# A change to a kernel

A Trainium2 kernel in Tile for eight cores. Each change is traced through the code before it is run; then its result is given, and at the end why.

## The inputs

From the reference program:

~~~python
kernel_name = 'mk_prb_d1_jaxref_r4_b561d4'
_drawn_inputs = setup_float32
def setup_float32(seed: int=0):
    np.random.seed(seed)
    _w = jnp.asarray
    def _L0_attn_setup():
        import jax, jax.numpy as jnp
        import numpy as np
        D_MODEL = 512
        NUM_HEADS = 16
        DK = D_MODEL // NUM_HEADS
        key = jax.random.key(0)
        kx, kq, kk, kv, ko = jax.random.split(key, 5)
        s = 1.0 / np.sqrt(D_MODEL)
        return {'x': jax.random.normal(kx, (4, 512, D_MODEL), dtype=jnp.float32), 'Wq': jax.random.normal(kq, (D_MODEL, D_MODEL), dtype=jnp.float32) * s, 'Wk': jax.random.normal(kk, (D_MODEL, D_MODEL), dtype=jnp.float32) * s, 'Wv': jax.random.normal(kv, (D_MODEL, D_MODEL), dtype=jnp.float32) * s, 'Wo': jax.random.normal(ko, (D_MODEL, D_MODEL), dtype=jnp.float32) * s}
    _L0_attn_in = _L0_attn_setup()
    def _L0_ffn_setup():
        import jax, jax.numpy as jnp
        import numpy as np
        B, S, H, I = (1, 64, 512, 1536)
        def _quantized_matmul(x, w, scale):
            wq = w.astype(jnp.float8_e4m3fn).astype(x.dtype)
            y = jnp.einsum('bsi,io->bso', x, wq)
            return y * scale
        key = jax.random.key(0)
        ks = jax.random.split(key, 7)
        return {'x': jax.random.normal(ks[0], (B, S, H), dtype=jnp.float32), 'gate_w': jax.random.normal(ks[1], (H, I), dtype=jnp.float32) * 0.02, 'up_w': jax.random.normal(ks[2], (H, I), dtype=jnp.float32) * 0.02, 'down_w': jax.random.normal(ks[3], (I, H), dtype=jnp.float32) * 0.02, 'gate_scale': jax.random.uniform(ks[4], (I,), dtype=jnp.float32, minval=0.5, maxval=1.5), 'up_scale': jax.random.uniform(ks[5], (I,), dtype=jnp.float32, minval=0.5, maxval=1.5), 'down_scale': jax.random.uniform(ks[6], (H,), dtype=jnp.float32, minval=0.5, maxval=1.5)}
    _L0_ffn_in = _L0_ffn_setup()
    _d = {'L0_attn_x': _L0_attn_in['x'], 'L0_attn_Wq': _L0_attn_in['Wq'], 'L0_attn_Wk': _L0_attn_in['Wk'], 'L0_attn_Wv': _L0_attn_in['Wv'], 'L0_attn_Wo': _L0_attn_in['Wo'], 'L0_ffn_gate_w': _L0_ffn_in['gate_w'], 'L0_ffn_up_w': _L0_ffn_in['up_w'], 'L0_ffn_down_w': _L0_ffn_in['down_w'], 'L0_ffn_gate_scale': _L0_ffn_in['gate_scale'], 'L0_ffn_up_scale': _L0_ffn_in['up_scale'], 'L0_ffn_down_scale': _L0_ffn_in['down_scale']}
    _x0 = _d['L0_attn_x']
    _d['L0_attn_x'] = jax.random.normal(jax.random.fold_in(jax.random.key(0), 1), (4, 1024, 512), dtype=_x0.dtype)
    del _x0
    return _d
def setup_float32(seed=0):
    import zlib
    import numpy as np
    out = dict(_drawn_inputs(seed))
    spreads = {}
    factors = {}
    for name, (base, spread) in spreads.items():
        noise = np.random.default_rng([zlib.crc32(name.encode()), seed]).standard_normal(out[name].shape)
        drawn = base * np.exp(spread * noise) if base else spread * noise
        out[name] = jnp.asarray(drawn.astype(out[name].dtype))
    for name, factor in factors.items():
        out[name] = (out[name] * factor).astype(out[name].dtype)
    return out
def setup_inputs():
    return {k: jnp.asarray(v).astype(jnp.bfloat16) for k, v in setup_float32(0).items()}
~~~

## The kernel

This version passes the check below.

~~~python
import contextlib
from concourse import mybir
import concourse.bass as bass
from concourse.masks import make_identity
from concourse.libnrt import PhysicalAddress, get_dma_mask_from_physical, logical_to_physical_core_id
BF = mybir.dt.bfloat16
F32 = mybir.dt.float32
I16 = mybir.dt.int16
I32 = mybir.dt.int32
AX = mybir.AxisListType
ALU = mybir.AluOpType
ACT = mybir.ActivationFunctionType
GROUPS = [list(range(8))]
def input_shard_spec():
    return {
        "L0_attn_x": (("core_a", "core_b"), None, None),
        "L0_attn_Wq": ("hbm", None),
        "L0_attn_Wk": ("hbm", None),
        "L0_attn_Wv": ("hbm", None),
        "L0_attn_Wo": (("core_a", "core_b", "hbm"), None),
        "L0_ffn_gate_w": (("core_a", "core_b"), "hbm"),
        "L0_ffn_up_w": (("core_a", "core_b"), "hbm"),
        "L0_ffn_down_w": (("core_a", "core_b"), "hbm"),
        "L0_ffn_gate_scale": ("hbm",),
        "L0_ffn_up_scale": ("hbm",),
        "L0_ffn_down_scale": ("hbm",),
    }
FULL = {0: [[(0, 0, 0, 512)], [(1, 128, 0, 384), (3, 384, 384, 128)]],
        1: [[(k, 0, 0, 512)] for k in range(5)] + [[(5, 128, 0, 384), (7, 384, 384, 128)]]}
def rounds_of(c):
    own = [[(g, *e) for e in rnd] for g in range(2) for rnd in FULL[c]]
    both = [[(g, 4 * c + 2, 256, 256 * g, 256) for g in range(2)]]
    at = len(own) if c == 0 else len(FULL[c])
    return own[:at] + both + own[at:]
def phys_of(arm, r):
    return logical_to_physical_core_id(arm.logical - arm.logical % 8 + r, arm.node_id_4, trn_type="TRN2")
def route(arm, src, dst):
    return get_dma_mask_from_physical(phys_of(arm, src), phys_of(arm, dst))
def ones_in(mask):
    return bin(mask).count("1")
def kernel(tc, ins, outs):
    with tc.manual_schedule(engines=None):
        kernel_body(tc, ins, outs)
def kernel_body(tc, ins, outs):
    nc = tc.nc
    x = ins["L0_attn_x"]
    out = outs[0]
    with contextlib.ExitStack() as st:
        sb = st.enter_context(tc.tile_pool(name="sb", bufs=1))
        work = st.enter_context(tc.tile_pool(name="work", bufs=3))
        ppool = st.enter_context(tc.tile_pool(name="pp", bufs=10))
        ps = st.enter_context(tc.tile_pool(name="ps", bufs=4, space=bass.MemoryType.PSUM))
        pss = st.enter_context(tc.tile_pool(name="pss", bufs=1, space=bass.MemoryType.PSUM))
        qpool = st.enter_context(tc.tile_pool(name="qpool", bufs=1))
        early_st = contextlib.ExitStack()
        early = early_st.enter_context(tc.tile_pool(name="early", bufs=1))
        x_sb = sb.tile([128, 8, 512], BF, name="x_sb")
        wnat = {n: early.tile([128, 2, 512], BF, name=n + "n") for n in ("Wq", "Wk", "Wv")}
        def loadx(eng, t, n):
            eng.dma_start(out=x_sb[:, t:t + n, :],
                          in_=x[0, 128 * t:128 * (t + n), :].rearrange("(t p) d -> p t d", p=128))
        def loadw(eng, n):
            eng.dma_start(out=wnat[n][:], in_=ins["L0_attn_" + n][:, :].rearrange("(t p) d -> p t d", p=128))
        loadx(nc.sync, 0, 1)
        loadx(nc.scalar, 1, 1)
        loadx(nc.sync, 2, 1)
        loadx(nc.scalar, 3, 1)
        loadw(nc.sync, "Wq")
        loadw(nc.scalar, "Wk")
        gl = early.tile([128, 768], BF, name="gl")
        ul = early.tile([128, 768], BF, name="ul")
        dl = qpool.tile([128, 3, 256], BF, name="dl")
        gsb = early.tile([128, 768], BF, name="gsb")
        usb = early.tile([128, 768], BF, name="usb")
        dsb = qpool.tile([128, 256], BF, name="dsb")
        won = early.tile([64, 512], BF, name="won")
        loadx(nc.sync, 4, 2)
        loadx(nc.scalar, 6, 2)
        loadw(nc.sync, "Wv")
        nc.sync.dma_start(out=gl[:], in_=ins["L0_ffn_gate_w"][:, :])
        nc.sync.dma_start(out=gsb[:], in_=ins["L0_ffn_gate_scale"][:].partition_broadcast(128))
        nc.sync.dma_start(out=ul[:], in_=ins["L0_ffn_up_w"][:, :])
        nc.sync.dma_start(out=usb[:], in_=ins["L0_ffn_up_scale"][:].partition_broadcast(128))
        nc.sync.dma_start(out=dl[:], in_=ins["L0_ffn_down_w"][:, :].rearrange("(a p) d -> p a d", p=128))
        nc.sync.dma_start(out=dsb[:], in_=ins["L0_ffn_down_scale"][:].partition_broadcast(128))
        ident = sb.tile([128, 128], BF, name="ident")
        make_identity(nc, ident[:])
        mhalf = sb.tile([128, 1], F32, name="mhalf")
        nc.gpsimd.memset(mhalf[:], -0.5)
        warm = sb.tile([128, 1], F32, name="warm")
        nc.scalar.activation(out=warm[:], in_=mhalf[:], func=ACT.Exp)
        V = sb.tile([128, 8, 8, 33], BF, name="V")
        nc.gpsimd.memset(V[:, :, :, 32:33], 1.0)
        pid = nc.partition_id()
        h = pid % 2
        nc.sync.dma_start(out=won[:], in_=ins["L0_attn_Wo"][:, :])
        gq = sb.tile([128, 768], BF, name="gq")
        uq = sb.tile([128, 768], BF, name="uq")
        dq = sb.tile([128, 1024], BF, name="dq")
        gw = sb.tile([128, 8, 768], BF, name="gw")
        uw = sb.tile([128, 8, 768], BF, name="uw")
        dw = sb.tile([128, 8, 1024], BF, name="dw")
        snd = [sb.tile([128, 2, 256], BF, name=f"snd{i}") for i in range(2)]
        attT = [sb.tile([128, 2, 2, 256], BF, name=f"attT{i}") for i in range(2)]
        osb = [sb.tile([128, 512], BF, name=f"osb{j}") for j in range(4)]
        og = [sb.tile([128, 7, 512], BF, name=f"og{j}") for j in range(4)]
        shared = [t[:] for t in (gw, uw, dw, *attT, *og)]
        cc = st.enter_context(tc.collective(replica_groups=GROUPS, shared_outs=shared, sems=15))
        def bcast(dst, src, k):
            cc.remote_dma_broadcast_einops(dst, src, remote_sem=cc.sems[k], repeat="R p f -> S p R f")
            cc.wait_inc(cc.sems[k], 16, acquire=[dst])
        def send(arm, dst_ap, src_ap, k, dst):
            me = arm.logical % 8
            pa = PhysicalAddress.from_phys(phys_of(arm, dst))
            cc.remote_dma(dst_ap, src_ap, remote_sem=cc.sems[k], pid=pa.pnc, routing_id=pa.rid,
                          dma_engine_mask=route(arm, me, dst))
        def evac(dst, src, eng):
            if eng == "v":
                nc.vector.tensor_copy(dst, src)
            else:
                nc.scalar.copy(dst, src)
        wT = {n: sb.tile([128, 4, 256], BF, name=n + "T") for n in wnat}
        def transpose4(dst, src, eng):
            p = ps.tile([128, 4, 128], BF, name="tp", tag="ps")
            for k in range(4):
                nc.tensor.transpose(p[:, k, :], src[:, 128 * k:128 * k + 128], ident[:])
            evac(dst, p[:], eng)
        def transpose_w(n, o, eng):
            transpose4(wT[n][:, :, 128 * o:128 * o + 128], wnat[n][:, o, :], eng)
        def transpose_wo(eng):
            p = ps.tile([128, 4, 64], BF, name="tpo", tag="ps")
            for k in range(4):
                nc.tensor.transpose(p[:, k, :], won[:, 128 * k:128 * k + 128], ident[0:64, 0:64])
            evac(dq[:, 768:1024].rearrange("p (k o) -> p k o", k=4), p[:], eng)
        xnT = sb.tile([128, 4, 1024], BF, name="xnT")
        xown = sb.tile([128, 4, 4, 128], BF, name="xown")
        mvs, rss, xns = {}, {}, {}
        s6s, ves = {}, {}
        def ln_stats(t):
            s6s[t] = work.tile([128, 6], F32, name="s6")
            nc.vector.bn_stats(s6s[t][:], x_sb[:, t, :])
        def ln_aggr(t):
            mvs[t] = work.tile([128, 2], F32, name="mv", bufs=4)
            nc.vector.bn_aggr(mvs[t][:], s6s[t][:])
        def ln_rstd(t):
            ve = work.tile([128, 1], F32, name="ve")
            nc.vector.tensor_scalar(ve[:], mvs[t][:, 1:2], 1e-5, None, op0=ALU.add)
            rss[t] = work.tile([128, 1], F32, name="rs", bufs=4)
            nc.gpsimd.tensor_tensor(rss[t][:], ve[:], mhalf[:], op=ALU.pow)
        def ln_norm(t):
            xns[t] = early.tile([128, 512], BF, name="xn", bufs=6)
            nc.vector.tensor_scalar(xns[t][:], x_sb[:, t, :], mvs[t][:, 0:1], rss[t][:], op0=ALU.subtract, op1=ALU.mult)
        def ln_t(t, eng):
            transpose4(xnT[:, :, 128 * t:128 * t + 128], xns[t][:], eng)
        QTT = sb.tile([128, 2048], BF, name="QTT")
        KTT = sb.tile([128, 2048], BF, name="KTT")
        QT = [QTT[:, 0:1024], QTT[:, 1024:2048]]
        KT = [KTT[:, 0:1024], KTT[:, 1024:2048]]
        def qk(n, dst, g, lo, w, eng):
            p = ps.tile([128, 512], F32, name="mm", tag="ps")
            for k in range(4):
                nc.tensor.matmul(p[:, 0:w], lhsT=wT[n][:, k, 128 * g:128 * g + 128], rhs=xnT[:, k, lo:lo + w],
                                 start=(k == 0), stop=(k == 3))
            evac(dst[g][:, lo:lo + w], p[:, 0:w], eng)
        def vproj(t, eng):
            p = ps.tile([128, 256], F32, name="mmv", tag="ps")
            for k in range(4):
                nc.tensor.matmul(p[:], lhsT=xnT[:, k, 128 * t:128 * t + 128], rhs=wT["Wv"][:, k, :],
                                 start=(k == 0), stop=(k == 3))
            evac(V[:, t, :, 0:32], p[:].rearrange("p (h d) -> p h d", h=8), eng)
        MAGIC = float(1.5 * 2.0 ** 20)
        qtmp = {}
        def quant_a(src, nm):
            e = qpool.tile([128, 768], I16, name="qe")
            nc.vector.tensor_scalar(e[:], src.bitcast(I16), 0x7F80, None, op0=ALU.bitwise_and)
            qtmp[nm] = e2 = qpool.tile([128, 768], BF, name="qe2", bufs=2)
            nc.vector.tensor_scalar(e2[:], e[:].bitcast(BF), 2.0 ** -6, MAGIC, op0=ALU.max, op1=ALU.mult)
        def quant_b1(src, nm, eng):
            qtmp[nm, "t"] = t = qpool.tile([128, 768], F32, name="qt")
            eng.tensor_tensor(t[:], src, qtmp[nm][:], op=ALU.add)
        def quant_b2(nm, eng):
            t = qtmp[nm, "t"]
            qtmp[nm, "r"] = r = qpool.tile([128, 768], BF, name="qr", bufs=2)
            eng.tensor_tensor(r[:], t[:], qtmp[nm][:], op=ALU.subtract)
        def quant_c(dst, scale, nm):
            r = qtmp[nm, "r"]
            rv = r[:].rearrange("p (a c) -> p a c", a=3) if nm == "d" else r[:]
            nc.vector.tensor_tensor(dst, rv, scale, op=ALU.mult)
        Pt = {}
        def score_round(c, rnd):
            s = pss.tile([128, 4, 512], F32, name="sc")
            for (g, kt, qo, po, w) in rnd:
                for hh in range(4):
                    r = slice(32 * hh, 32 * hh + 32)
                    nc.tensor.matmul(s[:, hh, po:po + w], lhsT=KT[g][r, 128 * kt:128 * kt + 128],
                                     rhs=QT[g][r, 512 * c + qo:512 * c + qo + w], start=True, stop=True)
            pt = ppool.tile([128, 4, 512], BF, name="pt")
            nc.scalar.activation(out=pt[:], in_=s[:], func=ACT.Exp, scale=float(32 ** -0.5))
            for (g, kt, qo, po, w) in rnd:
                if kt >= 4 * c:
                    nc.gpsimd.affine_select(out=pt[:, :, po:po + 128], in_=pt[:, :, po:po + 128],
                                            pattern=[[0, 4], [1, 128]], compare_op=ALU.is_ge, fill=0.0,
                                            base=0, channel_multiplier=-1)
                Pt[g, c, kt] = (pt, po - qo)
        RC = sb.tile([128, 2, 8, 4, 1], F32, name="RC")
        an = sb.tile([128, 8, 2, 4, 32], BF, name="an")
        anf = an[:].rearrange("p t g h d -> p (t g h) d")
        def av(g, t0):
            c = t0 // 4
            p = ps.tile([128, 2, 4, 33], F32, name="av", tag="ps")
            for b in range(2):
                t = t0 + b
                for hh in range(4):
                    for kt in range(t + 1):
                        pt, d = Pt[g, c, kt]
                        q0 = 128 * (t - 4 * c) + d
                        nc.tensor.matmul(p[:, b, hh, :], lhsT=pt[:, hh, q0:q0 + 128], rhs=V[:, kt, 4 * g + hh, :],
                                         start=(kt == 0), stop=(kt == t))
            rc = RC[:, g, t0:t0 + 2]
            nc.vector.reciprocal(rc, p[:, :, :, 32:33])
            nc.vector.tensor_tensor(an[:, t0:t0 + 2, g], p[:, :, :, 0:32], rc.to_broadcast([128, 2, 4, 32]), op=ALU.mult)
        onec = sb.tile([128, 1], BF, name="onec")
        nc.gpsimd.memset(onec[:], 1.0)
        N_SUMS = 128 * 64
        def check_sums():
            rc = RC[:].rearrange("p g t h o -> p (g t h o)")
            lo = work.tile([128, 64], F32, name="lo")
            nc.vector.tensor_scalar(lo[:], rc, 1e-30, None, op0=ALU.is_ge)
            ok = work.tile([128, 64], BF, name="ok")
            nc.vector.scalar_tensor_tensor(ok[:], rc, 1e20, lo[:], op0=ALU.is_le, op1=ALU.mult)
            return ok
        def count_sums(ok, p):
            nc.tensor.matmul(p, lhsT=onec[:], rhs=ok[:], start=True, stop=True)
            cnt = work.tile([1, 1], I32, name="cnti")
            with nc.allow_low_precision("a count below 2**14"):
                nc.vector.tensor_reduce(cnt[:], p, axis=AX.X, op=ALU.add)
            return cnt
        def attention_true_max():
            sc = float(32 ** -0.5)
            ki = ppool.tile([128, 1024], I32, name="ki", tag="pt")
            nc.gpsimd.iota(ki[:], pattern=[[1, 1024]], base=0, channel_multiplier=-1)
            kp = ppool.tile([128, 1024], F32, name="kp", tag="pt")
            nc.vector.tensor_copy(kp[:], ki[:])
            with tc.For_i(0, 2, 1, hint_engines=()) as g:
                first = work.tile([128, 1], F32, name="first")
                nc.vector.memset(first[:], 0.0)
                with tc.For_i(0, 8, 1, hint_engines=()) as t:
                    pen = ppool.tile([128, 1024], F32, name="pen", tag="pt")
                    nc.vector.tensor_scalar(pen[:], kp[:], first[:], -3.0e38, op0=ALU.is_gt, op1=ALU.mult)
                    nc.vector.tensor_scalar(first[:], first[:], 128.0, None, op0=ALU.add)
                    for hh in range(4):
                        r = slice(32 * hh, 32 * hh + 32)
                        s = pss.tile([128, 4, 512], F32, name="sc")
                        sp = s[:, 0:2, :].rearrange("p a b -> p (a b)")
                        qkh = ppool.tile([32, 1152], BF, name="qkh", tag="pt")
                        nc.vector.tensor_copy(qkh[:, 0:128], QTT[r, bass.ds(g * 1024 + t * 128, 128)])
                        nc.vector.tensor_copy(qkh[:, 128:1152], KTT[r, bass.ds(g * 1024, 1024)])
                        for c in range(2):
                            nc.tensor.matmul(s[:, c, :], lhsT=qkh[:, 0:128], rhs=qkh[:, 128 + 512 * c:640 + 512 * c],
                                             start=True, stop=True)
                        sf = ppool.tile([128, 1024], F32, name="sf", tag="pt")
                        nc.vector.tensor_tensor(sf[:], sp, pen[:], op=ALU.add)
                        nb = work.tile([128, 1], F32, name="nb")
                        nc.vector.tensor_reduce(nb[:], sf[:], axis=AX.X, op=ALU.max)
                        nc.vector.tensor_scalar(nb[:], nb[:], -sc, None, op0=ALU.mult)
                        pr = ppool.tile([128, 1024], BF, name="pr", tag="pt")
                        nc.scalar.activation(out=pr[:], in_=sf[:], func=ACT.Exp, scale=sc, bias=nb[:])
                        tp = s[:, 2, :].bitcast(BF).rearrange("p (a b) -> p a b", a=8)
                        for kt in range(8):
                            nc.tensor.transpose(tp[:, kt, :], pr[:, 128 * kt:128 * kt + 128], ident[:])
                        prT = ppool.tile([128, 8, 128], BF, name="prT", tag="pt")
                        nc.vector.tensor_copy(prT[:], tp)
                        pa = s[:, 3, 0:33]
                        for kt in range(8):
                            nc.tensor.matmul(pa.unsqueeze(1), lhsT=prT[:, kt, :], rhs=V[:, kt, bass.ds(g * 4 + hh, 1), :],
                                             start=(kt == 0), stop=(kt == 7))
                        rc = work.tile([128, 1], F32, name="rc1")
                        nc.vector.reciprocal(rc[:], pa[:, 32:33])
                        nc.vector.tensor_scalar(anf[:, bass.ds(t * 8 + g * 4 + hh, 1), :], pa[:, 0:32].unsqueeze(1), rc[:], None,
                                                op0=ALU.mult)
        def turn(big):
            pvs = []
            for i in range(2):
                p = big[:, i, :].bitcast(BF).rearrange("p (j b g q) -> p j b g q", j=2, b=2, g=2)
                for a in range(8):
                    j, b, g = 2 * i + a // 4, a // 2 % 2, a % 2
                    nc.tensor.transpose(p[:, a // 4, b, g, :], an[:, 2 * j + b, g].rearrange("p h d -> p (h d)"), ident[:])
                pvs.append(p.rearrange("p j b g q -> p j b (g q)"))
            return pvs
        def stage(pvs):
            for i in range(2):
                nc.vector.tensor_copy(snd[i][:].unsqueeze(2), pvs[i][:, :, bass.ds(1 - h, 1), :])
            for i in range(2):
                nc.scalar.copy(attT[i][:, :, bass.ds(h, 1), :], pvs[i][:, :, bass.ds(h, 1), :])
        def exchange_send(js):
            for arm in tc.SwitchCoreId([mybir.EngineType.Pool], n=256):
                me = arm.logical % 8
                for j in js:
                    send(arm, attT[j // 2][:, j % 2, me % 2, :], snd[j // 2][:, j % 2, :], 3 + j, me ^ 1)
                for j in js:
                    cc.wait_inc(cc.sems[3 + j], ones_in(route(arm, me ^ 1, me)), acquire=[attT[j // 2][:, j % 2, 1 - me % 2, :]])
        gwv = gw[:].rearrange("p (k s) c -> p k s c", k=4)
        uwv = uw[:].rearrange("p (k s) c -> p k s c", k=4)
        dwv = dw[:, :, 0:768].rearrange("p (r s) (a c) -> p r a s c", r=4, a=3)
        wov = dw[:, :, 768:1024].rearrange("p r (k o) -> p k r o", k=4)
        xo = xown[:].rearrange("p k j t -> p k (j t)")
        hT = []
        pgs = {}
        def take_own(k):
            nc.vector.tensor_copy(xown[:, k].unsqueeze(2),
                                  xnT[:, k, :].rearrange("p (j s t) -> p j s t", j=4, s=2)[:, :, bass.ds(h, 1), :])
        held = []
        def ffn_gate(m, hold=False):
            hf, cc0 = m // 6, (m % 6) * 128
            pgs[m] = pg = ps.tile([128, 512], F32, name="mmg", tag="ps")
            for k in range(4):
                nc.tensor.matmul(pg[:], lhsT=gwv[:, k, hf, cc0:cc0 + 128], rhs=xo[:, k, :], start=(k == 0), stop=(k == 3))
            th = work.tile([128, 512], F32, name="th", bufs=2)
            nc.scalar.activation(out=th[:], in_=pg[:], func=ACT.Tanh, scale=0.5)
            def rest():
                sg = pgs[m] = work.tile([128, 512], F32, name="sg", bufs=2)
                nc.vector.scalar_tensor_tensor(sg[:], th[:], 1.0, pg[:], op0=ALU.add, op1=ALU.mult)
            held.append(rest) if hold else rest()
        def ffn_up(m, hold=False):
            hf, cc0 = m // 6, (m % 6) * 128
            pu = ps.tile([128, 512], F32, name="mmu", tag="ps")
            for k in range(4):
                nc.tensor.matmul(pu[:], lhsT=uwv[:, k, hf, cc0:cc0 + 128], rhs=xo[:, k, :], start=(k == 0), stop=(k == 3))
            def rest():
                nc.vector.scalar_tensor_tensor(hT[m][:], pgs[m][:], 0.5, pu[:], op0=ALU.mult, op1=ALU.mult)
            held.append(rest) if hold else rest()
        def final_ffn(j, lo, w, ms=range(12), p=None):
            if p is None:
                p = ps.tile([128, 512], F32, name="mmo", tag="ps")
            pv = p[:, 0:w] if w < 512 else p[:].rearrange("p (s c) -> p s c", s=2)
            for m in ms:
                rhs = dwv[:, m // 3, m % 3, lo // 256, lo % 256:lo % 256 + w] if w < 512 else dwv[:, m // 3, m % 3, :, :]
                nc.tensor.matmul(pv, lhsT=hT[m][:, 128 * j:128 * j + 128], rhs=rhs, start=(m == 0), stop=False)
            return p
        def final_attn(p, j, lo, w):
            for k in range(4):
                nc.tensor.matmul(p[:, 0:w].rearrange("p (r o) -> p r o", o=64),
                                 lhsT=attT[j // 2][:, j % 2, k // 2, 128 * (k % 2):128 * (k % 2) + 128],
                                 rhs=wov[:, k, lo // 64:(lo + w) // 64, :],
                                 start=False, stop=(k == 3))
            nc.vector.tensor_tensor(osb[j][:, lo:lo + w].unsqueeze(1), p[:, 0:w].unsqueeze(1),
                                    x_sb[:, bass.ds(2 * j + h, 1), lo:lo + w], op=ALU.add)
        def out_send(j, lo, w, k):
            ov = out[:, 256 * j:256 * j + 256, lo:lo + w].rearrange("b (s p) d -> p b s d", p=128)
            hi = lo + w
            for arm in tc.SwitchCoreId([mybir.EngineType.Pool, mybir.EngineType.SP, mybir.EngineType.Activation], n=256):
                me = arm.logical % 8
                if me:
                    send(arm, og[j][:, me - 1, lo:hi], osb[j][:, lo:hi], k, 0)
                else:
                    cc.wait_entry_barrier(synchronizes=[])
                    cc.wait_inc(cc.sems[k], sum(ones_in(route(arm, r, 0)) for r in range(1, 8)), acquire=[og[j][:, :, lo:hi]])
                    nc.sync.dma_start(out=out[0, 256 * j:256 * j + 128, lo:hi], in_=osb[j][:, lo:hi])
                    nc.sync.dma_start(out=ov[:, 1:4, 0, :], in_=og[j][:, 1:7:2, lo:hi])
                    nc.scalar.dma_start(out=ov[:, :, 1, :], in_=og[j][:, 0:7:2, lo:hi])
        warm_ps = pss.tile([128, 4, 512], F32, name="sc")
        wv_ = warm_ps[:].rearrange("p a b -> p (a b)").bitcast(BF)
        def spin(n):
            for i in range(n):
                nc.tensor.transpose(wv_[:, 128 * (i % 8):128 * (i % 8) + 128], ident[:], ident[:])
        spin(32)
        ln_stats(0)
        ln_stats(1)
        ln_aggr(0)
        ln_stats(2)
        ln_rstd(0)
        ln_aggr(1)
        ln_rstd(1)
        ln_stats(3)
        ln_norm(0)
        ln_aggr(2)
        ln_norm(1)
        ln_rstd(2)
        ln_aggr(3)
        ln_rstd(3)
        transpose_w("Wq", 0, "s")
        spin(8)
        transpose_w("Wk", 0, "s")
        spin(4)
        ln_t(0, "s")
        transpose_w("Wq", 1, "v")
        ln_t(1, "s")
        spin(4)
        ln_norm(2)
        ln_norm(3)
        ln_t(2, "s")
        transpose_w("Wk", 1, "v")
        qk("Wq", QT, 0, 0, 256, "s")
        ln_t(3, "v")
        ln_stats(4)
        ln_aggr(4)
        ln_rstd(4)
        qk("Wk", KT, 0, 0, 256, "s")
        transpose_w("Wv", 0, "s")
        quant_a(gl[:], "g")
        qk("Wq", QT, 0, 256, 256, "s")
        qk("Wk", KT, 0, 256, 256, "s")
        transpose_w("Wv", 1, "v")
        NPS, NP = 4, 10
        SEM = 0.12
        clk = {"pe": 10.0, "s": 10.1, "v": 11.3, "p": 7.4}
        slots = [0.0] * NPS
        slot_i = [0]
        psl = [0.0] * NP
        done = {("q", 0, 0): 10.2, ("k", 0, 0): 10.2, "wq1": 7.0, "wk1": 8.2, "ga": 10.2, ("st", 4): 9.9, "wv0": 9.9, "wv1": 11.4}
        INF = 1e9
        BIAS = {"v": 0.0, "s": 0.0}
        def dep(needs):
            return max([0.0] + [done.get(n, INF) for n in needs])
        class U:
            def __init__(self, name, fn, pe, ev, needs=(), after=0.0):
                self.name, self.fn, self.pe, self.ev, self.needs, self.after = name, fn, pe, ev, needs, after
            def start(self):
                return max(clk["pe"], dep(self.needs), slots[slot_i[0] % NPS], self.after)
            def emit(self):
                s0 = self.start()
                end = clk["pe"] = s0 + self.pe
                eng = min(self.ev, key=lambda e: max(clk[e], end + SEM) + self.ev[e] + BIAS[e])
                self.fn(eng)
                fin = clk[eng] = max(clk[eng], end + SEM) + self.ev[eng]
                slots[slot_i[0] % NPS] = fin + SEM
                slot_i[0] += 1
                done[self.name] = fin + SEM
        class Gate(U):
            def emit(self):
                s0 = self.start()
                end = clk["pe"] = s0 + self.pe
                self.fn("s")
                clk["s"] = max(clk["s"], end + SEM) + 0.48
                fin = clk["v"] = max(clk["v"], clk["s"] + SEM) + 0.6
                slots[slot_i[0] % NPS] = fin + SEM
                slot_i[0] += 1
                done[self.name] = end
                done[self.name + ("sg",)] = fin
        class Round:
            def __init__(self, c, rnd, i):
                self.c, self.rnd, self.i = c, rnd, i
                self.gs = {e[0] for e in rnd}
            def start(self):
                need = [(n, g, self.c) for n in "qk" for g in self.gs]
                return max(clk["pe"], dep(need), done.get("sc", 0.0), psl[self.i % NP])
            def emit(self):
                end = clk["pe"] = self.start() + 0.47
                score_round(self.c, self.rnd)
                fin = clk["s"] = max(clk["s"], end + SEM) + 1.76
                done["sc"] = fin + SEM
                psl[self.i % NP] = INF
                users[self.i % NP] = {(g, self.c) for g in self.gs}
                for (g, kt, qo, po, w) in self.rnd:
                    if kt >= 4 * self.c:
                        fin = clk["p"] = max(clk["p"], fin + SEM) + 0.58
                    done["p", g, self.c, kt] = fin + SEM
        users = {}
        class AV(U):
            def emit(self):
                U.emit(self)
                _, g, t0 = self.name
                if t0 % 4 == 2:
                    for i, left in users.items():
                        if (g, t0 // 4) in left:
                            left.discard((g, t0 // 4))
                            if not left:
                                psl[i] = clk["pe"] + SEM
        class B:
            def __init__(self, name, fn, eng, cost, needs=(), delay=0.0):
                self.name, self.fn, self.eng, self.cost, self.needs, self.delay = name, fn, eng, cost, needs, delay
            def start(self):
                return max(clk[self.eng], dep(self.needs))
            def emit(self):
                fin = clk[self.eng] = self.start() + self.cost
                self.fn()
                done[self.name] = fin + SEM + self.delay
        V512, V512F = {"v": 0.33, "s": 0.48}, {"v": 0.6, "s": 0.48}
        rounds = [Round(c, rnd, i) for i, (c, rnd) in enumerate((c, rnd) for c in range(2) for rnd in rounds_of(c))]
        qu = lambda n, dst, g, c: U((n[1], g, c), lambda e: qk(n, dst, g, 512 * c, 512, e), 1.05, V512F,
                                    [("x", t) for t in range(4 * c, 4 * c + 4)] + (["wq1", "wk1"] if g else []))
        for t in range(4):
            done["x", t] = 9.0
        lnt = lambda t: U(("x", t), lambda e: ln_t(t, e), 0.27, V512, [("n", t)])
        vp = lambda t: U(("v", t), lambda e: vproj(t, e), 0.54, {"v": 0.33, "s": 0.32}, ["wv0", "wv1", ("x", t)])
        avu = lambda g, t0: AV(("av", g, t0), lambda e: av(g, t0), 0.1 * (2 * t0 + 3) + 0.1, {"v": 0.65},
                               [("p", g, t0 // 4, kt) for kt in range(t0 + 2)] + [("v", kt) for kt in range(t0 + 2)])
        units = [qu("Wq", QT, 1, 0), qu("Wk", KT, 1, 0)]
        units += [vp(t) for t in range(4)]
        units += [lnt(t) for t in range(4, 8)]
        units += [qu("Wq", QT, 0, 1), qu("Wk", KT, 0, 1)]
        units += [qu("Wq", QT, 1, 1), qu("Wk", KT, 1, 1)]
        units += [avu(g, t0) for g in range(2) for t0 in (0, 2)]
        units += [vp(t) for t in range(4, 8)]
        units += [U("wo", transpose_wo, 0.15, {"v": 0.2, "s": 0.35}, after=19.0)]
        units += [avu(g, t0) for g in range(2) for t0 in (4, 6)]
        for m in range(12):
            units.append(Gate(("fg", m), lambda e, m=m: ffn_gate(m, hold[0]), 1.05, None, ["gw", "xo"] + [("fu", m - 2)] * (m > 1) + ["att"] * (m > 9)))
            units.append(U(("fu", m), lambda e, m=m: ffn_up(m, hold[0]), 1.05, {"v": 0.6}, ["uw", "late", ("fg", m)]))
        dlf = dl[:].rearrange("p a c -> p (a c)")
        dqv = dq[:, 0:768].rearrange("p (a c) -> p a c", a=3)
        dscale = dsb[:].unsqueeze(1).to_broadcast([128, 3, 256])
        def stats(t):
            ln_stats(t)
            ln_aggr(t)
            ln_rstd(t)
        st_ = lambda t: B(("st", t), lambda: stats(t), "v", 1.0, delay=0.75)
        nm_ = lambda t: B(("n", t), lambda: ln_norm(t), "v", 0.33, [("st", t)])
        bg = [st_(5), nm_(4), st_(6), nm_(5), st_(7), nm_(6), nm_(7),
              B("gb1", lambda: quant_b1(gl[:], "g", nc.gpsimd), "p", 1.7, ["ga"]),
              B("gb", lambda: quant_b2("g", nc.gpsimd), "p", 1.7, ["gb1"]),
              B("ua", lambda: quant_a(ul[:], "u"), "v", 0.8),
              B("gc", lambda: (quant_c(gq[:], gsb[:], "g"), bcast(gw[:], gq[:], 0)), "v", 0.47, ["gb"]),
              B("ub1", lambda: quant_b1(ul[:], "u", nc.gpsimd), "p", 1.7, ["ua", "gb"]),
              B("ub", lambda: quant_b2("u", nc.vector), "v", 1.0, ["ub1", "gc"]),
              B("uc", lambda: (quant_c(uq[:], usb[:], "u"), bcast(uw[:], uq[:], 1)), "v", 0.47, ["ub"]),
               B("xo", lambda: [take_own(k) for k in range(4)], "v", 0.8, [("x", t) for t in range(4, 8)]),
               B("da", lambda: quant_a(dlf, "d"), "v", 0.7, ["xo", "uc", ("fu", 1)]),
               B("db", lambda: (quant_b1(dlf, "d", nc.vector), quant_b2("d", nc.vector)), "v", 1.9, ["da"]),
               B("dc", lambda: (quant_c(dqv, dscale, "d"), bcast(dw[:], dq[:], 2)), "v", 0.47, ["db", "wo"])]
        def open_late():
            nonlocal late
            early_st.close()
            late = st.enter_context(tc.tile_pool(name="late", bufs=1, reuse_waits="tile"))
            hT.extend(late.tile([128, 512], BF, name=f"hT{m}") for m in range(12))
        late = None
        bg.append(B("late", open_late, "p", 0.0, ["uc", "wv0", "wv1", "wo"] + [("x", t) for t in range(4, 8)]))
        ln = [b for b in bg if b.name[0] in ("st", "n")]
        bgs = [ln, [b for b in bg if b.eng == "v" and b not in ln], [b for b in bg if b.eng == "p"]]
        def attention_left():
            return rounds or any(u.name[0] == "av" for u in units)
        hold = [False]
        def tail_steps():
            ok = check_sums()
            hold[0] = True
            yield
            big = pss.tile([128, 4, 512], F32, name="sc")
            pvs = turn(big)
            cnt = count_sums(ok, big[0:1, 3, 0:64])
            yield
            yield
            hold[0] = False
            n_ok = nc.values_load(cnt[:], min_val=0, max_val=N_SUMS)
            stage(pvs)
            with tc.If(n_ok < N_SUMS):
                attention_true_max()
                stage(turn(pss.tile([128, 4, 512], F32, name="sc")))
            exchange_send([0, 1, 2, 3])
            for fn in held:
                fn()
            yield
        steps = tail_steps()
        while rounds or units or any(bgs):
            if not attention_left():
                done["att"] = 0.0
                next(steps, None)
            if "gc" in done and "gw" not in done:
                done["gw"] = done["gc"] + 6.0
            if "uc" in done and "uw" not in done:
                done["uw"] = max(done["uc"] + 6.0, done["gw"] + 4.5)
            pick = None
            if rounds and rounds[0].start() <= clk["pe"] + 0.3:
                pick = rounds[0]
            else:
                cands = [u for u in units if u.start() < INF] + rounds[:1]
                cands = [u for u in cands if u.start() < INF]
                soon = [u for u in cands if u.start() <= clk["pe"] + 0.05]
                pick = soon[0] if soon else min(cands, key=lambda u: u.start(), default=None)
            t_pick = pick.start() if pick else INF
            ready = [b for b in bgs if b and b[0].start() < INF and b[0].start() <= t_pick + (0.8 if b[0].name not in ("da", "db", "dc") else 2.5)]
            if ready:
                ready[0].pop(0).emit()
                continue
            assert pick is not None
            (units if pick in units else rounds).remove(pick)
            pick.emit()
        for _ in steps:
            pass
        pieces = [(j, lo, 256) for j in range(4) for lo in (0, 256)]
        early_ps = [final_ffn(*pieces[k], range(11)) for k in range(2)]
        for k in range(2):
            final_ffn(*pieces[k], [11], early_ps[k])
        for k, piece in enumerate(pieces):
            final_attn(early_ps[k] if k < 2 else final_ffn(*piece), *piece)
            out_send(*piece, 7 + k)
~~~

## The check

Each version is built for the chip and then run in the instruction-level simulator with its race detector on. The run must end, and the outputs must be finite and agree with the reference within bounds. A version can fail by a data race, a semaphore race, a deadlock, NaN or inf, wrong values, a read of memory that it has not written, or a refusal by the build. The simulator fills memory that was never written with NaN and refuses most reads of bytes that still belong to an earlier tile. Tile gives a tile its slot at its first write; tiles of one tag take their slots in the order in which the code first writes them, while other ready work may be reordered; a deadlock over slots is found when the kernel is built. The race detector takes semaphore waits and drains, with what follows from them, as order. Queue order serves between TensorE's matmuls and transposes, except in the row-tile case below; on another engine it does not order a compute instruction's write after an earlier compute instruction's read, whatever the distance. It also counts as data races, when nothing orders them, two engines on one PSUM bank and 32-partition quadrant, reads included; two matmuls from different row tiles of one tiling mode into one bank and quadrant; and two Pool instructions in which different Q7 cores both read or both write the same 16 partitions, the cores being counted from each operand's start partition. A wait on an engine's compute instruction covers its earlier compute instructions. Most reads of SBUF or PSUM bytes last written under another tensor's name are refused, padding included.

## Change 1, to the kernel above

~~~diff
--- before.py
+++ after.py
@@ -143,10 +143,8 @@
             mvs[t] = work.tile([128, 2], F32, name="mv", bufs=4)
             nc.vector.bn_aggr(mvs[t][:], s6s[t][:])
         def ln_rstd(t):
-            ve = work.tile([128, 1], F32, name="ve")
-            nc.vector.tensor_scalar(ve[:], mvs[t][:, 1:2], 1e-5, None, op0=ALU.add)
             rss[t] = work.tile([128, 1], F32, name="rs", bufs=4)
-            nc.gpsimd.tensor_tensor(rss[t][:], ve[:], mhalf[:], op=ALU.pow)
+            nc.gpsimd.tensor_scalar(rss[t][:], mvs[t][:, 1:2], 1e-5, -0.5, op0=ALU.add, op1=ALU.pow)
         def ln_norm(t):
             xns[t] = early.tile([128, 512], BF, name="xn", bufs=6)
             nc.vector.tensor_scalar(xns[t][:], x_sb[:, t, :], mvs[t][:, 0:1], rss[t][:], op0=ALU.subtract, op1=ALU.mult)
~~~

### Trace

1. The diff has one hunk, in `ln_rstd(t)`.
   - It removes the `ve` tile (pool `work`, bufs 3, `[128, 1]` F32) and the VectorE add of 1e-5 that wrote it.
   - It replaces the Pool `tensor_tensor` pow on `ve` and `mhalf` with a Pool `tensor_scalar` that reads `mvs[t][:, 1:2]` and writes `rss[t]`, with immediates 1e-5 (add) and -0.5 (pow).
   - No PSUM bank, named semaphore or tag other than `ve` is touched.

2. Is anything left reading `ve`? The name occurs only in the removed lines. The line `s6s, ves = {}, {}` leaves an unused dict, as before. `mhalf` keeps one reader, `nc.scalar.activation(out=warm[:], in_=mhalf[:], func=ACT.Exp)`, and its memset stays. No read is left dangling, and SBUF need shrinks by one small tag.

3. Are the operands legal for Pool? `mvs[t]` comes from `work`, an SBUF pool, and `rss[t]` does too. The ban on GpSimd reaching PSUM does not apply. `mvs[t][:, 1:2]` starts 4 bytes into an F32 row, which meets the element-size rule on the Trainium skill's SBUF page. Both operands are 128 partitions by one column, so the shapes agree.

4. Does Pool accept the operation? The removed line ran `op=ALU.pow` on Pool with F32 operands, so pow exists there as a tensor-tensor op. The Trainium skill does not say whether Pool's tensor-scalar form takes add followed by pow. The call form with two immediates and two ops matches `nc.vector.tensor_scalar(e2[:], e[:].bitcast(BF), 2.0 ** -6, MAGIC, op0=ALU.max, op1=ALU.mult)`, though that one is on VectorE. Nothing printed contradicts Pool taking it; a build refusal stays a residual risk.

5. Are the values the same? The old path computed `var + 1e-5` into F32, then `ve ** -0.5` with `mhalf` = -0.5. The new one computes `(var + 1e-5) ** -0.5`, with op0 before op1 and the scalars in that order. The output is F32. The base is positive because the variance from `bn_aggr` is not negative, so pow yields no NaN. With x drawn from a normal, the variance is near 1 and the result near 1. At most the last bits differ, and `xns` is rounded to BF afterwards.

6. Who orders `mvs[t]` before Pool reads it? The writer is `nc.vector.bn_aggr(mvs[t][:], s6s[t][:])`, and the reader is now on another engine. Tile tracks tile accesses and emits the semaphore wait itself; the kernel body is not inside a `tile_critical`. The write covers both columns, so column 1 is written before the read. The race question closes there for t = 0. For t = 7, `stats(t)` issues stats, aggr, rstd in the same order.

7. Does slot reuse break? `mv` has 4 slots, so t = 4 takes t = 0's.
   - Readers of `mvs[0]` are now Pool's `tensor_scalar` and VectorE's `ln_norm(0)`. Both are emitted ahead of `ln_aggr(4)`, as are `ln_norm(2)` and `ln_norm(3)`.
   - The release of `mv` 0 depends on all accessors, Pool's included, and `ln_norm(0)` already waits for `rss[0]`.
   - For t = 5, 6 and 7 the slots belong to t = 1, 2 and 3, whose norms were also emitted earlier. `rs` has the same four slots and the same last reader, `ln_norm`.
   - No wait points backwards in emission order, so no cycle forms.

8. Do Pool neighbours conflict over Q7 cores? The new instruction's operands start at partition 0 and span 128 partitions, so each core keeps its native 16. Neighbours such as `memset(V...)`, the quantisation adds and `affine_select` also start at partition 0 over 128 partitions. No two different cores meet on one group of 16.

9. Does the emission order move? The build-time model uses `B(("st", t), ..., "v", 1.0, delay=0.75)`, whose constants are unchanged, so units are picked in the same order. The extra Pool work costs only time. `done` entries order emission, while real ordering comes from Tile's waits.

10. Does the removed VectorE add carry away a needed wait? It separated `bn_aggr` from later VectorE work, but `ln_norm(t)` reads `mvs[t][:, 0:1]`, and Tile tracks that read against `bn_aggr` directly. The `rss[t]` wait also follows the Pool read, which itself follows `bn_aggr`.

11. Weighing: no race, slot cycle, unwritten read or value change follows. The riskiest new access is Pool's read of `mvs[t][:, 1:2]`, closed by the full `bn_aggr` write and Tile's tracked dependency. The only remaining doubt is acceptance of add-then-pow in Pool's tensor-scalar form. The forecast is a pass.

Verdict before the run: it passes the check (chance of passing: 85 in 100).

### Result

The version was refused by the build.

~~~text
AssertionError: tensor_scalar on nc.gpsimd: op0=add and op1=pow must each be one of bypass, add, subtract, mult, max, min, is_equal, is_gt, is_ge, is_le, is_lt, the Pool engine's TENSOR_SCALAR op set (neuron-cc: NCC_IXCG966 "Instruction engine check failed (Pool)"; a bit-vector op pair is a Vector-engine-only form there, NCC_IBIR766). not_equal and the bit-vector ops run on nc.vector.tensor_scalar; divide, pow, mod and abs_max on neither engine's tensor_scalar
~~~

## Trying a fix

The message refuses `tensor_scalar` on `nc.gpsimd` with op0=add and op1=pow. Its list for Pool holds add but not pow, and it says that pow runs on neither engine's `tensor_scalar`. The call is the one that the change put into `ln_rstd`. Step 4 left this acceptance open. The removed line ran pow as a Pool `tensor_tensor` against `mhalf`, a different form, which built. A repair has to take pow out of the immediate form and still spare the VectorE add and the `ve` tile. Moving the add and pow pair to VectorE's `tensor_scalar` cannot help. So Pool adds 1e-5 into `rss[t]`, then raises it in place with `mhalf`. No other printed `tensor_scalar` uses pow.

~~~diff
--- before.py
+++ after.py
@@ -145,5 +145,6 @@
         def ln_rstd(t):
             rss[t] = work.tile([128, 1], F32, name="rs", bufs=4)
-            nc.gpsimd.tensor_scalar(rss[t][:], mvs[t][:, 1:2], 1e-5, -0.5, op0=ALU.add, op1=ALU.pow)
+            nc.gpsimd.tensor_scalar(rss[t][:], mvs[t][:, 1:2], 1e-5, None, op0=ALU.add)
+            nc.gpsimd.tensor_tensor(rss[t][:], rss[t][:], mhalf[:], op=ALU.pow)
         def ln_norm(t):
             xns[t] = early.tile([128, 512], BF, name="xn", bufs=6)
~~~

Add is in the Pool list, and pow returns to the form that built before. The new risk is the in-place pow: it reads what the previous Pool instruction wrote. Both cover 128 partitions from 0, so each Q7 core keeps its own 16, and Tile tracks the dependency. `ln_norm` waits for the last write. No tile or slot is added, and the arithmetic is the original one. A pass is likely. Chance of passing: 93 in 100.

The patched version passed the check.

The run confirms that Pool accepts the lone add and the in-place pow, and that the detector finds no race between them; the patched version was not run on a chip. The patch cures the fault. The VectorE add and the `ve` tile stay removed; given up is the fusion into one instruction, since Pool now runs two, the second depending on the first. No other place needs mending.

## Why change 1 failed

The rule comes from the build's message: an instruction form has its own set of ops on each engine, and every op of the pair must belong to it. Operands, memory and shapes play no part in this refusal. Before the change the lines were safe because the add ran alone on VectorE, in a form that takes it, and the power was computed by a two-tensor instruction with the exponent held in a constant tile.

On a chip. The build refuses this version, so no program exists and nothing reaches a chip.

The trace in hindsight. Step 4 went wrong. It asked the right question, but then went on with "Nothing printed contradicts Pool taking it". The support offered was a `tensor_scalar` on VectorE with max and mult, which shows the call's shape on another engine and with other ops. The `tensor_tensor` pow on Pool is a different instruction form, so it shows nothing about `tensor_scalar` either.

The printed code held a hint. The passing kernel has no Pool `tensor_scalar` and no `pow` in any `tensor_scalar`. It keeps a constant tile `mhalf` filled with -0.5 in place of an immediate exponent. That detour suggested a limit on the op, though it did not prove one. The separate VectorE add and its `ve` tile were not forced by the limit: the patched version does the add on Pool, in `rss[t]`, and passes.

Step 11 named this as the only remaining doubt and still forecast a pass; the verdict put the chance at 85 in 100.

Step 7 says that `ln_norm(0)` to `ln_norm(3)` are all emitted before `ln_aggr(4)`; the printed order bears that out.

To carry over. When a change fuses two instructions into one, check each op against the op set of that instruction form on that engine: here `pow` was accepted in Pool's `tensor_tensor`, and the message rules it out of `tensor_scalar` on both engines.
